# A change to a kernel

A Trainium2 kernel in raw Bass. Each change is traced through the code before it is run; then its result is given, and at the end why.

## The inputs

The reference program's inputs, by name, type and shape:

~~~text
x: float32 [6250, 256]
src: int32 [106250]
dst: int32 [106250]
L0_gnn_W1: float32 [256, 256]
L0_gnn_b1: float32 [256]
L0_gnn_W2: float32 [256, 256]
L0_gnn_b2: float32 [256]
L0_mix_W_qkv: float32 [256, 384]
L0_mix_W_out: float32 [128, 256]
L0_mix_b_out: float32 [256]
L0_ffn_W1: float32 [256, 1024]
L0_ffn_b1: float32 [1024]
L0_ffn_Wg: float32 [1024, 8]
L0_ffn_bg: float32 [8]
L0_ffn_Wd: float32 [8, 1024, 256]
L0_ffn_bd: float32 [8, 256]
L1_gnn_W_self: float32 [256, 256]
L1_gnn_W_neigh: float32 [256, 256]
L1_gnn_b: float32 [256]
L1_mix_w_qkv: float32 [256, 768]
L1_mix_b_qkv: float32 [768]
L1_mix_norm_g: float32 [256]
L1_mix_norm_b: float32 [256]
L1_mix_w_fc1: float32 [256, 768]
L1_mix_b_fc1: float32 [768]
L1_mix_w_fc2: float32 [768, 256]
L1_mix_b_fc2: float32 [256]
L1_ffn_sW1: float32 [256, 256]
L1_ffn_sb1: float32 [256]
L1_ffn_sW2: float32 [256, 128]
L1_ffn_sb2: float32 [128]
L1_ffn_sW3: float32 [128, 256]
L1_ffn_sb3: float32 [256]
L1_ffn_eW1: float32 [4, 256, 128]
L1_ffn_eb1: float32 [4, 128]
L1_ffn_eW2: float32 [4, 128, 64]
L1_ffn_eb2: float32 [4, 64]
L1_ffn_eW3: float32 [4, 64, 256]
L1_ffn_eb3: float32 [4, 256]
L1_ffn_gW: float32 [256, 4]
L1_ffn_gb: float32 [4]
~~~

## The kernel

This version passes the check below. Parts that the changes do not touch are left out, as marked.

~~~python
from contextlib import ExitStack
import concourse.bass as bass
from concourse import mybir
F32 = mybir.dt.float32
BF16 = mybir.dt.bfloat16
I32 = mybir.dt.int32
ALU = mybir.AluOpType
ACT = mybir.ActivationFunctionType
AX = mybir.AxisListType
P = 128
N = 6250
D = 256
E = 106250
T = -(-N // P)
LAST = N - (T - 1) * P
CH = -(-E // P)
CHR = 896
KC = CHR // P
PAD_DST = 8191
RING = 16
VIS = -(-(CH + T - 1) // RING) * RING
VI = VIS // RING
VC = CHR // P
# ... lines 24 to 29 stand in the diff
    def __init__(self, eng, sem, per=0):
        self.eng, self.sem, self.per, self.base, self.k = eng, sem, per, 0, 0
    def tile(self, t):
        assert self.k in (0, self.per)
        self.base, self.k = t * self.per, 0
        return self
    def __call__(self, ins):
        self.k += 1
        ins.then_inc(self.sem, 1)
        self.eng.wait_ge(self.sem, self.base + self.k)
class Step:
    def __init__(self, sem, depth=2):
        self.sem, self.depth = sem, depth
    def after(self, t):
# ... lines 44 to 60 stand in the diff
        def sb(name, shape, dt=F32):
            return ctx.enter_context(nc.sbuf_tensor(name, shape, dt))
        stage_sems = []
        def sem(name, keep=False):
            s = nc.alloc_semaphore(name=name)
            if not keep:
                stage_sems.append(s)
            return s
# ... lines 69 to 72 left out
        def dram(name, shape, dt=F32):
            return nc.dram_tensor(name, shape, dt, kind="Internal").ap()
        XN = sb("XN", [P, T * D])
        AR = sb("AR", [P, T * D + T * (D + 1)])
        ACC = AR[:, 0:T * D]
        KV = AR[:, T * D:T * (2 * D + 1)].rearrange("p (t c) -> p t c", c=D + 1)
        KVf = AR[:, T * D:T * (2 * D + 1)]
        R = AR[:, T * D:2 * T * D]
        WD = AR[:, 0:NE * HC * D]
        rows = sb("rows", [P, RING * D])
        wreg = sb("wreg", [P, 3600])
        work = sb("work", [P, 2048])
        mring = sb("mring", [P, 4 * P])
        idx_stage = sb("idx_stage", [P, RING], I32)
        src_idx = sb("src_idx", [P, CHR], I32)
        dst_rel = sb("dst_rel", [P, CHR])
        acc_at = sb("acc_at", [1, CHR], I32)
        ident = sb("ident", [P, P])
        iota = sb("iota", [P, P])
        bias_rows = sb("bias_rows", [P, 2 * D])
        stats = sb("stats", [P, 6])
        mv = sb("mv", [P, T, 6])
        rstd = sb("rstd", [P, T])
        nmr = sb("nmr", [P, T])
        dinv = sb("dinv", [P, T])
        invdeg = sb("invdeg", [P, T])
        deg = sb("deg", [P, T])
        newton = sb("newton", [P, 2 * T])
        gate = sb("gate", [P, T * NE])
        gtmp = sb("gtmp", [P, T * NE])
        gsml = sb("gsml", [P, 2 * T])
        ps = [ctx.enter_context(nc.psum_tensor(f"ps{b}", [P, 512], F32)) for b in range(8)]
# ... lines 105 to 111 stand in the diff
        s_m = sem("s_m", keep=True)
        s_st = sem("s_st", keep=True)
        s_go = sem("s_go", keep=True)
        s_g = [sem(f"s_g{u}", keep=True) for u in range(RING)]
        def bc(ap, parts=P):
            return ap.partition_broadcast(parts)
        def rsqrt(v, link, x, y, t, n):
            yi, ti = y.bitcast(I32), t.bitcast(I32)
            link(v.tensor_scalar(ti, x.bitcast(I32), 1, None, ALU.logical_shift_right))
            link(v.tensor_scalar(yi, ti, -1.0, MAGIC, ALU.mult, ALU.add))
            for _ in range(4):
                link(v.tensor_tensor(t, y, y, ALU.mult))
                link(v.tensor_tensor(t, t, x, ALU.mult))
                link(v.tensor_scalar(t, t, -0.5, 1.5, ALU.mult, ALU.add))
                link(v.tensor_tensor(y, y, t, ALU.mult))
        def row_stats(v, x, s_chain):
            with v.Fori(0, T) as i:
                v.bn_stats(mv[:, bass.ds(i, 1), :].rearrange("p t c -> p (t c)"), x[:, bass.ds(i * D, D)]).then_inc(s_chain, 1)
            v.wait_ge(s_chain, T)
        def norm_factors(v, link, var=newton[:, T:2 * T], tmp=newton[:, 0:T]):
# ... lines 132 to 146 left out
        ones = KVf[:, 7000:7000 + P]
# ... lines 148 to 151 left out
        with nc.Block() as block:
            s_x, s_e, s_sp, s_cst, s_iota = (sem(n) for n in ("x_in", "e_in", "e_pad", "consts", "iotas"))
            s_ef, s_et, s_oh, s_hm, s_dg = (sem(n) for n in ("ef", "et", "oh", "hm", "dg"))
            s_ds, s_tot, s_cv, s_vr, s_vf, s_vt = (sem(n) for n in ("ds", "tot", "cv", "vr", "vf", "vt"))
            s_at, s_ad, s_v0, s_lnf, s_xn, s_ve, s_sl = (sem(n) for n in ("at", "ad", "v0", "lnf", "xn0", "ve", "sl"))
# ... lines 157 to 181 left out
            def _(g):
# ... lines 183 to 190 left out
                g.affine_select(out=ident[:, :], in_=ident[:, :], compare_op=ALU.not_equal, fill=1.0, base=0,
                                pattern=[[-1, P]], channel_multiplier=1).then_inc(s_cst, 1)
# ... lines 193 to 197 left out
                for k in range(VC):
                    for a, pad in enumerate((src_pad, dst_pad)):
                        g.indirect_dma_start(out=e_i[:, a, k, :], out_offset=None, in_=pad,
                                             in_offset=bass.IndirectOffsetOnAxis(ap=newton[:, k:k + 1].bitcast(I32), axis=0)
                                             ).then_inc(s_vr, 16)
            @block.scalar
            def _(a):
                a.wait_ge(s_lnf, 1)
                with a.Fori(0, T) as i:
                    x = XN[:, bass.ds(i * D, D)]
                    a.activation(x, x, ACT.Identity, bias=nmr[:, bass.ds(i, 1)], scale=rstd[:, bass.ds(i, 1)]).then_inc(s_xn, 1)
# ... lines 209 to 233 left out
            def _(v):
# ... lines 235 to 268 left out
                tot, end, first, last, cnt, vend, dlt, junk = c
# ... lines 270 to 311 left out
        def col(t):
            return bass.ds(t * D, D)
        xrow = [work[:, b * D:(b + 1) * D] for b in range(2)]
        xT = [work[:, (2 + b) * D:(3 + b) * D] for b in range(2)]
        small = work[:, 1024:2048]
        bias_ps = ps[7]
        def load_bias(sp, dst, src, s):
            sp.dma_start(dst, src.partition_broadcast(P)).then_inc(s, 16)
        def start(eng, *steps):
            for step in steps:
                eng.sem_inc(step.sem, step.depth)
        def steps(prefix, names):
            return [Step(sem(prefix + n)) for n in names.split()]
# ... lines 325 to 335 left out
            def _(sp):
                sp.dma_start(w1kv[:, :, 0:D], A["L0_gnn_W1"].rearrange("(c p) n -> p c n", p=P)).then_inc(s_w, 16)
                sp.dma_start(w1kv[:, :, D:2 * D], A["L0_mix_W_qkv"][:, P:3 * P].rearrange("(c p) n -> p c n", p=P)).then_inc(s_w, 16)
                to_table(sp, 0, h, s_tab)
            @block.gpsimd
            def _(g):
                g.memset(KV[:, :, D:D + 1], 1.0).then_inc(s_one, 1)
# ... lines 343 to 396 left out
            def _(sp):
                sp.dma_start(wq, A["L0_mix_W_qkv"][:, 0:P].rearrange("(c p) n -> p c n", p=P)).then_inc(s_w, 16)
                sp.dma_start(wout, A["L0_mix_W_out"]).then_inc(s_w, 16)
                sp.dma_start(w2, A["L0_gnn_W2"].rearrange("(c p) n -> p c n", p=P)).then_inc(s_w, 16)
                sp.wait_ge(s_w, 48)
            @block.scalar
            def _(a):
                start(a, ex)
                def a_ex(t, b):
                    a.wait_ge(*sub.after(t))
                    a.wait_ge(*cx.room(t))
                    a.activation(erow[b], KV[:, bass.ds(t, 1), 0:P].rearrange("p t c -> p (t c)"), ACT.Exp).then_inc(ex.sem, 1)
                tiles(a, (a_ex, 0))
# ... lines 410 to 458 left out
        def aggregate(phase, tab, sync=None):
            with nc.Block() as block:
# ... lines 461 to 463 left out
                def _(a):
                    with a.Fori(0, VI) as i:
                        for q in range(RING // 4):
                            a.wait_ge(s_mm, (i + phase * VI) * RING + 4 * q + 4)
                            a.copy(idx_stage[:, 4 * q:4 * q + 4], src_idx[:, bass.ds(i * RING + 4 * q, 4)]).then_inc(s_st, 1)
                @block.gpsimd
                def _(g):
                    with g.Fori(0, VI) as i:
                        for q in range(RING // 4):
                            g.wait_ge(s_st, (i + phase * VI) * (RING // 4) + q + 1)
                            g.sem_inc(s_go, 1)
                            for u in range(4 * q, 4 * q + 4):
                                g.indirect_dma_start(out=rows[:, u * D:(u + 1) * D], out_offset=None, in_=tab,
                                                     in_offset=bass.IndirectOffsetOnAxis(ap=idx_stage[:, u:u + 1], axis=0)
                                                     ).then_inc(s_g[u], 16)
                @block.tensor
                def _(pe):
                    with pe.Fori(0, VI) as i:
                        turn = i + phase * VI
# ... lines 483 to 489 left out
                def _(v):
# ... lines 491 to 494 left out
                    def add(i, u):
                        at = v.value_load(acc_at[0:1, bass.ds(i * RING + u, 1)], min_val=0, max_val=(T - 1) * D)
# ... lines 497 to 518 left out
        s_z = sem("r_zero")
        with nc.Block() as block:
            @block.gpsimd
            def _(g):
                g.memset(R[:, (T - 1) * D:T * D], 0.0).then_inc(s_z, 1)
        aggregate(0, table[0], fetch_x)
        x1 = [small[:, b * D:(b + 1) * D] for b in range(2)]
        zt = [small[:, (2 + b) * D:(3 + b) * D] for b in range(2)]
        xT2 = [rows[:, b * 512:(b + 1) * 512] for b in range(2)]
        with nc.Block() as block:
            row, tp, xt, mm, z, w1, r, h, rb, wr = steps("b_", "row tp xt mm z x1 r h rb wr")
            s_tab, s_b = sem("b_tab"), sem("b_bias")
            @block.sync
            def _(sp):
                to_table(sp, 1, h, s_tab)
            @block.gpsimd
            def _(g):
                start(g, rb, wr)
                def g_rb(t, b):
                    g.tensor_tensor(R[:, col(t)], R[:, col(t)], b_row2, ALU.add).then_inc(rb.sem, 1)
                def g_wr(t, b):
                    g.wait_ge(*row.after(t))
                    g.wait_ge(*w1.after(t))
                    g.tensor_copy(XN[:, col(t)], x1[b]).then_inc(wr.sem, 1)
                tiles(g, (g_rb, 0), (g_wr, 1))
            @block.scalar
            def _(a):
                start(a, row, xt)
                def a_row(t, b):
# ... lines 548 to 555 left out
            def _(pe):
                start(pe, tp, mm)
                def p_tp(t, b):
# ... lines 559 to 565 left out
                def p_mm(t, b):
# ... lines 567 to 572 left out
                    pe.matmul(ps[2 + b][:, D:2 * D], xT2[b][:, 3 * P:4 * P], w2[:, 1, :], start=False, stop=True).then_inc(mm.sem, 1)
                tiles(pe, (p_tp, 0), (p_mm, 1))
            @block.vector
            def _(v):
# ... lines 577 to 579 left out
                def v_z(t, b):
                    v.wait_ge(*w1.room(t))
                    v.scalar_tensor_tensor(ps[4 + b][:, 0:D], ACC[:, col(t)], dinv[:, bass.ds(t, 1)], bias_ps[:, 0:D],
                                           ALU.mult, ALU.add).then_inc(z.sem, 1)
                def v_x1(t, b):
                    v.wait_ge(*z.after(t))
                    v.wait_ge(*tp.room(t))
                    v.wait_ge(*wr.room(t))
                    v.scalar_tensor_tensor(x1[b], ps[4 + b][:, 0:D], 0.0, XN[:, col(t)], ALU.max, ALU.add).then_inc(w1.sem, 1)
                def v_r(t, b):
                    v.wait_ge(*mm.after(t))
                    v.wait_ge(*rb.after(t))
                    v.tensor_tensor(R[:, col(t)], R[:, col(t)], ps[2 + b][:, 0:D], ALU.add).then_inc(r.sem, 1)
                def v_h(t, b):
                    v.wait_ge(*z.after(t))
                    v.tensor_scalar(ACC[:, col(t)], ps[2 + b][:, D:2 * D], dinv[:, bass.ds(t, 1)], None, ALU.mult).then_inc(h.sem, 1)
# ... lines 596 to 601 left out
        with nc.Block() as block:
# ... lines 603 to 605 left out
            def _(g):
                start(g, rx)
                def g_rx(t, b):
                    g.tensor_tensor(R[:, col(t)], R[:, col(t)], XN[:, col(t)], ALU.add).then_inc(rx.sem, 1)
                tiles(g, (g_rx, 0))
            @block.vector
            def _(v):
                start(v, z, xp)
                def v_z(t, b):
                    v.wait_ge(*xp.room(t))
                    v.scalar_tensor_tensor(ps[4 + b][:, 0:D], ACC[:, col(t)], dinv[:, bass.ds(t, 1)], b_row,
                                           ALU.mult, ALU.add).then_inc(z.sem, 1)
                def v_xp(t, b):
                    v.wait_ge(*z.after(t))
                    v.wait_ge(*rx.after(t))
                    v.scalar_tensor_tensor(XN[:, col(t)], ps[4 + b][:, 0:D], 0.0, R[:, col(t)], ALU.max, ALU.add).then_inc(xp.sem, 1)
                tiles(v, (v_z, 0), (v_xp, 1))
                v.wait_ge(*xp.after(T - 1))
# ... lines 624 to 682 stand in the diff
                    pe.transpose(ps[b][:, 0:P], xrow[b][:, 0:P], ident[:, :])
# ... lines 684 to 803 stand in the diff
                sp.dma_start(wns[:, :, 0:D], A["L1_gnn_W_neigh"].rearrange("(c p) n -> p c n", p=P)).then_inc(s_w, 16)
                sp.dma_start(wns[:, :, D:2 * D], A["L1_gnn_W_self"].rearrange("(c p) n -> p c n", p=P)).then_inc(s_w, 16)
                load_bias(sp, b_row, A["L1_gnn_b"], s_w)
                load_bias(sp, b_row2, A["L1_mix_b_fc2"], s_w)
                to_table(sp, 2, tb, s_tab)
# ... lines 809 to 814 stand in the diff
                g.tensor_tensor(b_row, b_row, b_row2, ALU.add).then_inc(s_bs, 1)
                g.wait_ge(s_bs, 1)
                def g_rb(t, b):
                    g.wait_ge(*r.after(t))
                    g.tensor_tensor(R[:, col(t)], R[:, col(t)], b_row, ALU.add).then_inc(rb.sem, 1)
                def g_wr(t, b):
                    g.tensor_copy(XN[:, col(t)], x3[b][:, 0:D]).then_inc(wr.sem, 1)
# ... lines 822 to 828 stand in the diff
                    a.wait_ge(*wr.room(t))
                    a.activation(x3[b][:, 0:D], XN[:, col(t)], ACT.Identity, bias=nmr[:, bass.ds(t, 1)],
                                 scale=rstd[:, bass.ds(t, 1)]).then_inc(row.sem, 1)
                tiles(a, (a_row, 0))
            @block.tensor
            def _(pe):
                start(pe, tp, mm)
                pe.wait_ge(s_w, 4 * 16)
                pe.wait_ge(s_one, 2)
                def p_tp(t, b):
                    pe.wait_ge(*row.after(t))
                    pe.wait_ge(*xt.room(t))
                    pe.transpose(ps[b][:, 0:P], x3[b][:, 0:P], ident[:, :])
                    pe.transpose(ps[b][:, P:D], x3[b][:, P:D], ident[:, :]).then_inc(tp.sem, 1)
                def p_mm(t, b):
                    first, last = (isinstance(t, int) and t == q for q in (0, T - 1))
                    n = LAST if last else P
                    for c in range(2):
                        pe.matmul(ps[5 + c][:, 0:D + 1], x3[b][0:n, c * P:(c + 1) * P], x3[b][0:n, :], start=first, stop=last,
                                  skip_group_check=True)
                    pe.wait_ge(*xt.after(t))
                    pe.wait_ge(*tb.room(t))
                    pe.wait_ge(*r.room(t))
                    pe.matmul(ps[2 + b][:, :], xT3[b][:, 0:P], wns[:, 0, :], start=True, stop=False)
                    pe.matmul(ps[2 + b][:, :], xT3[b][:, P:D], wns[:, 1, :], start=False, stop=True).then_inc(mm.sem, 1)
# ... lines 854 to 860 stand in the diff
                def v_xt(t, b):
                    v.wait_ge(*tp.after(t))
                    v.wait_ge(*mm.room(t))
                    v.tensor_copy(xT3[b], ps[b][:, 0:D]).then_inc(xt.sem, 1)
                def v_r(t, b):
                    v.wait_ge(*mm.after(t))
                    v.tensor_tensor(R[:, col(t)], XN[:, col(t)], ps[2 + b][:, D:2 * D], ALU.add).then_inc(r.sem, 1)
                def v_tb(t, b):
                    v.tensor_copy(ACC[:, col(t)], ps[2 + b][:, 0:D]).then_inc(tb.sem, 1)
                tiles(v, (v_xt, 0), (v_r, 0), (v_tb, 0))
        wqkv = rows[:, 0:1536].rearrange("p (c n) -> p c n", c=2)
        gram = rows[:, 1536:2048].rearrange("p (c n) -> p c n", c=2)
        t1 = rows[:, 2048:2560].rearrange("p (c n) -> p c n", c=2)
        wq1T = rows[:, 2560:3072].rearrange("p (c n) -> p c n", c=2)
        abd = rows[:, 3072:3328].rearrange("p (c n) -> p c n", c=2)
        abT = rows[:, 3328:3584].rearrange("p (c n) -> p c n", c=2)
        bqc = rows[:, 3584:3586]
# ... lines 878 to 890 left out
        with nc.Block() as block:
            s_w, s_v, s_p, s_a, s_z3 = (sem("i_" + n) for n in "w v p a z".split())
            @block.sync
            def _(sp):
                sp.dma_start(wqkv, A["L1_mix_w_qkv"].rearrange("(c p) n -> p c n", p=P)).then_inc(s_w, 16)
                sp.dma_start(bqkv, A["L1_mix_b_qkv"].rearrange("(a n) -> a n", a=1)).then_inc(s_w, 16)
                sp.dma_start(bqc, A["L1_mix_b_qkv"][0:D].rearrange("(c p) -> p c", p=P), allow_slow_non_contiguous=True).then_inc(s_w, 16)
                sp.dma_start(fc1, A["L1_mix_w_fc1"].rearrange("(c p) n -> p c n", p=P)).then_inc(s_w, 16)
                sp.dma_start(fc2, A["L1_mix_w_fc2"].rearrange("(k p) n -> p k n", p=P)).then_inc(s_w, 16)
                sp.dma_start(lng, A["L1_mix_norm_g"].rearrange("(c p) -> p c", p=P), allow_slow_non_contiguous=True).then_inc(s_w, 16)
                sp.dma_start(lnb, A["L1_mix_norm_b"].rearrange("(c p) -> p c", p=P), allow_slow_non_contiguous=True).then_inc(s_w, 16)
                sp.dma_start(fb1, A["L1_mix_b_fc1"].rearrange("(k p) -> p k", p=P), allow_slow_non_contiguous=True).then_inc(s_w, 16)
                sp.wait_ge(s_w, 8 * 16)
            @block.gpsimd
            def _(g):
                g.memset(ACC, 0.0).then_inc(s_z3, 1)
                g.memset(rows[:, 3072:3328], 0.0).then_inc(s_z3, 1)
                g.memset(nval, float(N)).then_inc(s_z3, 1)
            @block.scalar
            def _(a):
                a.wait_ge(s_v, 13)
                for c in range(2):
                    a.activation(att[:, c, :], att[:, c, :], ACT.Exp, bias=nmx[:, c:c + 1], scale=64.0 ** -0.5).then_inc(s_a, 1)
            @block.tensor
            def _(pe):
# ... lines 916 to 933 left out
                for m in range(2):
                    for c in range(2):
                        ins = pe.transpose(ps[4][:, m * D + c * P:m * D + (c + 1) * P], wqkv[:, c, m * P:(m + 1) * P], ident[:, :])
# ... lines 937 to 987 left out
        ht = [work[:, 1536 + b * D:1536 + (b + 1) * D] for b in range(2)]
# ... lines 989 to 991 left out
        with nc.Block() as block:
            row, xc, tp, xt, gm, y, ln, t2, hx, f1, gl, f2, o, ry = steps("j_", "row xc tp xt gm y ln t2 hx f1 gl f2 o ry")
            s_c = sem("j_chain")
# ... lines 995 to 1005 left out
            def _(a):
                start(a, row, hx, gl)
                def a_row(t, b):
                    a.wait_ge(*tp.room(t))
                    a.copy(xrow[b], XN[:, col(t)]).then_inc(row.sem, 1)
                def a_hx(t, b):
                    a.wait_ge(*t2.after(t))
                    a.wait_ge(*f1.room(t))
                    for c in range(2):
                        ins = a.activation(hT1[b][:, c * P:(c + 1) * P], ps[1][:, c * P:(c + 1) * P], ACT.Identity,
                                           bias=lnb[:, c:c + 1], scale=lng[:, c:c + 1])
                    ins.then_inc(hx.sem, 1)
                def a_gl(t, b):
                    a.wait_ge(*f1.after(t))
                    a.wait_ge(*f2.room(t))
                    for k in range(6):
                        ins = a.activation(uT[b][:, k * P:(k + 1) * P], ps[4 + 2 * b + k // 4][:, k % 4 * P:(k % 4 + 1) * P], ACT.Gelu,
                                           bias=fb1[:, k:k + 1])
# ... lines 1024 to 1026 left out
            def _(pe):
                start(pe, tp, gm, t2, f1, f2)
                def p_tp(t, b):
# ... lines 1030 to 1033 left out
                def p_gm(t, b):
                    pe.wait_ge(*xt.after(t))
                    pe.wait_ge(*y.after(t - 1))
                    for c in range(2):
                        ins = pe.matmul(ps[2][:, 0:D], xT[b][:, c * P:(c + 1) * P], g1[:, c, :], start=c == 0, stop=c == 1)
# ... lines 1039 to 1067 left out
                def v_y(t, b):
                    v.wait_ge(*gm.after(t))
                    v.wait_ge(*xc.after(t))
                    v.wait_ge(*ry.room(t))
                    v.tensor_tensor(yt[b], XN[:, col(t)], ps[2][:, 0:D], ALU.add).then_inc(y.sem, 1)
# ... lines 1073 to 1095 left out
            def _(sp):
                sp.dma_start(gw, A["L1_ffn_gW"].rearrange("(c p) n -> p c n", p=P)).then_inc(s_w9, 16)
                load_bias(sp, gbr, A["L1_ffn_gb"], s_w9)
                sp.wait_ge(s_w9, 32)
            @block.vector
            def _(v):
                with v.Fori(0, T) as i:
                    v.scalar_tensor_tensor(R[:, col(i)], ACC[:, col(i)], invdeg[:, bass.ds(i, 1)], R[:, col(i)], ALU.mult,
                                           ALU.add).then_inc(s_r, 1)
                v.wait_ge(s_r, T)
                row_stats(v, R, s_sl)
                norm_factors(v, Chain(v, s_n))
        NG = 4
# ... lines 1109 to 1112 left out
            def _(g):
                start(g, wr)
                def g_wr(t, b):
                    g.wait_ge(*xt.after(t))
                    g.tensor_copy(XN[:, col(t)], xT[b]).then_inc(wr.sem, 1)
                tiles(g, (g_wr, 0))
            @block.scalar
            def _(a):
                start(a, row)
                def a_row(t, b):
                    a.wait_ge(*tp.room(t))
                    a.activation(xrow[b], R[:, col(t)], ACT.Identity, bias=nmr[:, bass.ds(t, 1)],
                                 scale=rstd[:, bass.ds(t, 1)]).then_inc(row.sem, 1)
                tiles(a, (a_row, 0))
# ... lines 1127 to 1166 left out
            def _(g):
                g.memset(wreg[:, 2048:2560], 0.0).then_inc(s_z5, 1)
# ... lines 1169 to 1189 left out
            def _(a):
                a.wait_ge(s_v, 2)
                a.activation(lgt, lgt, ACT.Exp).then_inc(s_a, 1)
                a.wait_ge(s_v, 42)
                a.activation(rank, rank, ACT.Exp).then_inc(s_a, 1)
# ... lines 1195 to 1228 left out
        wst = [small[:, 8 * b:8 * b + NG + 1] for b in range(2)]
        wT = [small[0:NG + 1, 64 + b * P:64 + (b + 1) * P] for b in range(2)]
# ... lines 1231 to 1236 left out
            def _(sp):
                with sp.Fori(0, T - 1) as i:
                    sp.wait_ge(*ad.after(i))
                    sp.dma_start(out[bass.ds(i * P, P), :], R[:, bass.ds(i * D, D)]).then_inc(s_o, 16)
                sp.wait_ge(*ad.after(T - 1))
                sp.dma_start(out[(T - 1) * P:N, :], R[0:LAST, (T - 1) * D:T * D]).then_inc(s_o, 16)
                sp.wait_ge(s_o, T * 16)
# ... lines 1244 to 1339 left out
~~~

## The check

Each version is built for the chip and then run in the instruction-level simulator with its race detector on. The run must end, and the outputs must be finite and agree with the reference within bounds. A version can fail by a data race, a semaphore race, a deadlock, NaN or inf, wrong values, a read of memory that it has not written, or a refusal by the build. The simulator fills memory that was never written with NaN and refuses most reads of bytes that still belong to an earlier tile. The race detector takes semaphore waits and drains, with what follows from them, as order. Queue order serves between TensorE's matmuls and transposes, except in the row-tile case below; on another engine it does not order a compute instruction's write after an earlier compute instruction's read, whatever the distance. It also counts as data races, when nothing orders them, two engines on one PSUM bank and 32-partition quadrant, reads included; two matmuls from different row tiles of one tiling mode into one bank and quadrant; and two Pool instructions in which different Q7 cores both read or both write the same 16 partitions, the cores being counted from each operand's start partition. A wait on an engine's compute instruction covers its earlier compute instructions. Most reads of SBUF or PSUM bytes last written under another tensor's name are refused, padding included.

## Change 1, to the kernel above

~~~diff
--- before.py
+++ after.py
@@ -24,6 +24,11 @@
 HID = 1024
 NE = 8
 HC = HID // P
+REG = (T + 1) * P
+JUNK = NE * REG
+ZERO = JUNK + P
+BLK = (N + NE * (P - 1)) // P
+SPARE = ZERO + P
 EPS = 1e-5
 MAGIC = 1597463007.0
 class Chain:
@@ -44,17 +49,18 @@
         return self.sem, t + 1 + self.depth
     def room(self, t):
         return self.sem, t + 1
-def tiles(eng, *parts):
+def tiles(eng, *parts, n=T):
     def turn(t, parity):
         for part, lag in parts:
-            if not isinstance(t, int) or 0 <= t - lag < T:
+            if not isinstance(t, int) or 0 <= t - lag < n:
                 part(t - lag, (parity + lag) % 2)
-    for t in range(3):
+    head = 3 + (n - 5) % 2
+    for t in range(head):
         turn(t, t % 2)
-    with eng.Fori(0, (T - 5) // 2) as i:
-        turn(2 * i + 3, 1)
-        turn(2 * i + 4, 0)
-    for t in range(T - 2, T + max(lag for _, lag in parts)):
+    with eng.Fori(0, (n - 2 - head) // 2) as i:
+        turn(2 * i + head, head % 2)
+        turn(2 * i + head + 1, (head + 1) % 2)
+    for t in range(n - 2, n + max(lag for _, lag in parts)):
         turn(t, t % 2)
 def build(nc, A, out):
     with ExitStack() as ctx:
@@ -105,7 +111,11 @@
         table = [dram(f"table{n}", [T * P, D]) for n in range(3)]
         src_pad, dst_pad = dram("src_pad", [CHR, P], I32), dram("dst_pad", [CHR, P], I32)
         at_dram = dram("at_dram", [CHR], I32)
-        h_spill = dram("h_spill", [T, P, HID])
+        h_sorted = dram("h_sorted", [SPARE, HID])
+        y_sorted = dram("y_sorted", [SPARE + BLK * P, D])
+        pos_all = sb("pos_all", [P, T], I32)
+        prob = sb("prob", [P, T])
+        pos_stage = sb("pos_stage", [P, 2], I32)
         s_pool0 = sem("s_pool0", keep=True)
         s_mm = sem("s_mm", keep=True)
         s_ac = sem("s_ac", keep=True)
@@ -624,59 +634,78 @@
                 row_stats(v, XN, s_sl)
                 norm_factors(v, Chain(v, s_n))
         ff1 = wreg[:, 0:2048].rearrange("p (c n) -> p c n", c=2)
-        wg = wreg[:, 2048:2048 + HC * NE].rearrange("p (k n) -> p k n", n=NE)
-        hb = wreg[:, 2112:2112 + HC]
-        bgr = wreg[:, 2120:2120 + NE]
-        i8 = wreg[:, 2128:2128 + NE]
-        bd = wreg[0:NE, 2304:2304 + D]
-        hT = [rows[:, b * HID:(b + 1) * HID] for b in range(2)]
-        hL = [rows[:, (2 + b) * HID:(3 + b) * HID] for b in range(2)]
+        b1row = wreg[:, 2048:2048 + HID]
+        wg = wreg[:, 3072:3072 + HC * NE].rearrange("p (k n) -> p k n", n=NE)
+        bgr, i8 = wreg[:, 3136:3144], wreg[:, 3144:3152]
+        ltri = wreg[:, 3152:3152 + P]
+        ones = wreg[:, 3280:3280 + P]
+        valid, junk_row = wreg[:, 3408:3408 + T], wreg[:, 3457:3457 + T]
+        cnt = wreg[:, 3506:3514]
+        pcol = wreg[:, 3514:3515]
+        hr = [rows[:, b * HID:(b + 1) * HID] for b in range(2)]
+        hT = [rows[:, (2 + b) * HID:(3 + b) * HID] for b in range(2)]
+        l8, key, sel, rnk = ([small[:, 64 * q + 8 * b:64 * q + 8 * b + 8] for b in range(2)] for q in range(4))
+        m1x, km, pos = ([small[:, 256 + 2 * q + b:257 + 2 * q + b] for b in range(2)] for q in range(3))
         s_wd = sem("s_wd")
+        bdtab = AR[:, NE * HC * D:NE * HC * D + NE * D]
         gate3 = gate[:, :].rearrange("p (t e) -> p t e", e=NE)
-        gtmp3 = gtmp[:, :].rearrange("p (t e) -> p t e", e=NE)
-        with nc.Block() as block:
-            row, tp, xt, mm, gl, lg, lc = steps("f_", "row tp xt mm gl lg lc")
-            s_w, s_sp, s_v, s_a = sem("f_w"), [sem("f_sp0"), sem("f_sp1")], sem("f_v"), sem("f_a")
+        with nc.Block() as block:
+            row, tp, xt, mm, hb, gl, t8, ht, lg, sl, pf, ps_ = steps("f_", "row tp xt mm hb gl t8 ht lg sl pf pos")
+            s_w, s_sc, s_c1, s_c2, s_k, s_kc = sem("f_w"), [sem("f_sc0"), sem("f_sc1")], sem("f_c1"), sem("f_c2"), sem("f_k"), sem("f_kc")
             @block.sync
             def _(sp):
                 sp.dma_start(ff1, A["L0_ffn_W1"].rearrange("(c p) n -> p c n", p=P)).then_inc(s_w, 16)
                 sp.dma_start(wg, A["L0_ffn_Wg"].rearrange("(k p) n -> p k n", p=P)).then_inc(s_w, 16)
-                sp.dma_start(hb, A["L0_ffn_b1"].rearrange("(k p) -> p k", p=P), allow_slow_non_contiguous=True).then_inc(s_w, 16)
+                load_bias(sp, b1row, A["L0_ffn_b1"], s_w)
                 load_bias(sp, bgr, A["L0_ffn_bg"], s_w)
-                sp.dma_start(bd, A["L0_ffn_bd"]).then_inc(s_w, 16)
-                sp.wait_ge(s_w, 5 * 16)
+                sp.wait_ge(s_w, 4 * 16)
                 for e in range(NE):
                     sp.dma_start(WD[:, e * HC * D:(e + 1) * HC * D].rearrange("p (k n) -> p k n", n=D),
                                  A["L0_ffn_Wd"][e].rearrange("(k p) n -> p k n", p=P)).then_inc(s_wd, 16)
-                for b in range(2):
-                    sp.sem_inc(s_sp[b], 16)
-                def s_h(t, b):
-                    sp.wait_ge(*gl.after(t))
-                    sp.dma_start(h_spill[bass.ds(t, 1)].rearrange("t p n -> (t p) n"), hT[b]).then_inc(s_sp[b], 16)
-                tiles(sp, (s_h, 0))
-                sp.wait_ge(s_sp[0], 16 * 26)
-                sp.wait_ge(s_sp[1], 16 * 25)
+                load_bias(sp, bdtab, A["L0_ffn_bd"].rearrange("e n -> (e n)"), s_wd)
+            @block.gpsimd
+            def _(g):
+                g.memset(ltri, 1.0).then_inc(s_k, 1)
+                g.memset(ones, 1.0).then_inc(s_k, 1)
+                g.memset(valid, 1.0).then_inc(s_k, 1)
+                g.memset(junk_row, 0.0).then_inc(s_k, 1)
+                g.iota(idx_stage[:, 0:1], pattern=[[0, 1]], base=0, channel_multiplier=1).then_inc(s_k, 1)
+                g.iota(idx_stage[:, 8:16], pattern=[[REG, NE]], base=0, channel_multiplier=0).then_inc(s_k, 1)
+                g.wait_ge(s_k, 6)
+                g.affine_select(out=ltri, in_=ltri, compare_op=ALU.is_gt, fill=0.0, base=0, pattern=[[1, P]],
+                                channel_multiplier=-1).then_inc(s_k, 1)
+                g.affine_select(out=valid[:, T - 1:T], in_=valid[:, T - 1:T], compare_op=ALU.is_gt, fill=0.0, base=LAST,
+                                pattern=[[0, 1]], channel_multiplier=-1).then_inc(s_k, 1)
+                def g_sc(t, b):
+                    g.wait_ge(*ps_.after(t))
+                    g.wait_ge(*gl.after(t))
+                    g.sem_inc(s_go, 1)
+                    g.indirect_dma_start(out=h_sorted, out_offset=bass.IndirectOffsetOnAxis(ap=pos_stage[:, b:b + 1], axis=0),
+                                         in_=hr[b], in_offset=None).then_inc(s_sc[b], 16)
+                tiles(g, (g_sc, 0))
+                g.wait_ge(s_sc[0], 16 * 25)
+                g.wait_ge(s_sc[1], 16 * 24)
             @block.scalar
             def _(a):
-                start(a, row, gl)
-                a.wait_ge(s_w, 5 * 16)
+                start(a, row, gl, ht)
                 def a_row(t, b):
                     a.wait_ge(*tp.room(t))
                     a.activation(xrow[b], XN[:, col(t)], ACT.Identity, bias=nmr[:, bass.ds(t, 1)],
                                  scale=rstd[:, bass.ds(t, 1)]).then_inc(row.sem, 1)
                 def a_gl(t, b):
-                    a.wait_ge(*mm.after(t))
+                    a.wait_ge(*hb.after(t))
+                    a.activation(hr[b], hr[b], ACT.Gelu).then_inc(gl.sem, 1)
+                def a_ht(t, b):
+                    a.wait_ge(*t8.after(t))
                     a.wait_ge(*lg.room(t))
-                    a.wait_ge(s_sp[b], 8 * (t - b) + 16)
-                    for k in range(HC):
-                        ins = a.activation(hT[b][:, k * P:(k + 1) * P], ps[2 + 2 * b + k // 4][:, k % 4 * P:(k % 4 + 1) * P],
-                                           ACT.Gelu, bias=hb[:, k:k + 1])
-                    ins.then_inc(gl.sem, 1)
-                tiles(a, (a_row, 0), (a_gl, 1))
+                    a.copy(hT[b][:, 0:512], ps[6][:, :])
+                    a.copy(hT[b][:, 512:1024], ps[7][:, :]).then_inc(ht.sem, 1)
+                tiles(a, (a_row, 0), (a_gl, 1), (a_ht, 2))
             @block.tensor
             def _(pe):
-                start(pe, tp, mm, lg)
-                pe.wait_ge(s_w, 5 * 16)
+                start(pe, tp, mm, t8, lg, pf)
+                pe.wait_ge(s_w, 4 * 16)
+                pe.wait_ge(s_k, 8)
                 def p_tp(t, b):
                     pe.wait_ge(*row.after(t))
                     pe.wait_ge(*xt.room(t))
@@ -684,120 +713,221 @@
                     pe.transpose(ps[b][:, P:D], xrow[b][:, P:D], ident[:, :]).then_inc(tp.sem, 1)
                 def p_mm(t, b):
                     pe.wait_ge(*xt.after(t))
-                    pe.wait_ge(*gl.room(t))
+                    pe.wait_ge(*hb.after(t - 1))
+                    for c in range(2):
+                        for h in range(2):
+                            ins = pe.matmul(ps[2 + h][:, :], xT[b][:, c * P:(c + 1) * P], ff1[:, c, h * 512:(h + 1) * 512],
+                                            start=c == 0, stop=c == 1)
+                    ins.then_inc(mm.sem, 1)
+                def p_t8(t, b):
+                    pe.wait_ge(*gl.after(t))
+                    pe.wait_ge(*ht.after(t - 1))
                     for k in range(HC):
-                        o = ps[2 + 2 * b + k // 4][:, k % 4 * P:(k % 4 + 1) * P]
-                        for c in range(2):
-                            ins = pe.matmul(o, ff1[:, c, k * P:(k + 1) * P], xT[b][:, c * P:(c + 1) * P], start=c == 0, stop=c == 1)
-                    ins.then_inc(mm.sem, 1)
+                        ins = pe.transpose(ps[6 + k // 4][:, k % 4 * P:(k % 4 + 1) * P], hr[b][:, k * P:(k + 1) * P], ident[:, :])
+                    ins.then_inc(t8.sem, 1)
                 def p_lg(t, b):
-                    pe.wait_ge(*gl.after(t))
-                    pe.wait_ge(*lc.room(t))
+                    pe.wait_ge(*ht.after(t))
+                    pe.wait_ge(*sl.after(t - 1))
                     for k in range(HC):
-                        ins = pe.matmul(ps[6 + b][:, 0:NE], hT[b][:, k * P:(k + 1) * P], wg[:, k, :], start=k == 0, stop=k == HC - 1)
+                        ins = pe.matmul(ps[4][:, 0:NE], hT[b][:, k * P:(k + 1) * P], wg[:, k, :], start=k == 0, stop=k == HC - 1)
                     ins.then_inc(lg.sem, 1)
-                tiles(pe, (p_tp, 0), (p_mm, 0), (p_lg, 1))
+                def p_pf(t, b):
+                    pe.wait_ge(*sl.after(t))
+                    pe.wait_ge(*ps_.after(t - 1))
+                    pe.matmul(ps[5][:, 0:NE], ltri, sel[b], start=True, stop=True)
+                    pe.matmul(ps[5][:, NE:2 * NE], ones, sel[b], start=True, stop=True).then_inc(pf.sem, 1)
+                tiles(pe, (p_tp, 0), (p_pf, 3), (p_mm, 1), (p_t8, 2), (p_lg, 2))
             @block.vector
             def _(v):
-                start(v, xt, lc)
-                v.wait_ge(s_w, 5 * 16)
+                start(v, xt, hb, sl, ps_)
+                link = Chain(v, s_kc)
+                v.wait_ge(s_w, 4 * 16)
+                v.wait_ge(s_k, 8)
+                link(v.tensor_copy(pcol, idx_stage[:, 0:1]))
+                link(v.tensor_copy(cnt, idx_stage[:, 8:16]))
+                link(v.tensor_scalar(i8, iota[:, 0:NE], -1.0, float(NE), ALU.mult, ALU.add))
+                link(v.tensor_scalar(junk_row, valid, -1.0, 1.0, ALU.mult, ALU.add))
+                link(v.tensor_scalar(pos[0], pcol, float(JUNK), None, ALU.add))
+                link(v.tensor_scalar(junk_row, junk_row, pos[0], None, ALU.mult))
+                c1, c2 = Chain(v, s_c1, 5), Chain(v, s_c2, 4)
                 def v_xt(t, b):
                     v.wait_ge(*tp.after(t))
                     v.wait_ge(*mm.room(t))
                     v.tensor_copy(xT[b], ps[b][:, 0:D]).then_inc(xt.sem, 1)
-                def v_lc(t, b):
+                def v_hb(t, b):
+                    v.wait_ge(*mm.after(t))
+                    v.wait_ge(*t8.room(t))
+                    if not isinstance(t, int) or t >= 2:
+                        v.wait_ge(s_sc[b], 8 * (t - b))
+                    v.tensor_tensor(hr[b][:, 0:512], ps[2][:, :], b1row[:, 0:512], ALU.add)
+                    v.tensor_tensor(hr[b][:, 512:1024], ps[3][:, :], b1row[:, 512:1024], ALU.add).then_inc(hb.sem, 1)
+                def v_sl(t, b):
+                    c1.tile(t)
                     v.wait_ge(*lg.after(t))
-                    v.tensor_tensor(gate[:, bass.ds(t * NE, NE)], ps[6 + b][:, 0:NE], bgr, ALU.add).then_inc(lc.sem, 1)
-                tiles(v, (v_xt, 0), (v_lc, 1))
+                    v.wait_ge(*pf.room(t))
+                    c1(v.tensor_tensor(l8[b], ps[4][:, 0:NE], bgr, ALU.add))
+                    c1(v.tensor_copy(gate[:, bass.ds(t * NE, NE)], l8[b]))
+                    c1(v.tensor_reduce(m1x[b], l8[b], AX.X, ALU.max))
+                    c1(v.scalar_tensor_tensor(key[b], l8[b], m1x[b], i8, ALU.is_equal, ALU.mult))
+                    c1(v.tensor_reduce(km[b], key[b], AX.X, ALU.max))
+                    v.tensor_scalar(sel[b], key[b], km[b], valid[:, bass.ds(t, 1)], ALU.is_equal, ALU.mult).then_inc(sl.sem, 1)
+                def v_pos(t, b):
+                    c2.tile(t)
+                    v.wait_ge(*pf.after(t))
+                    if not isinstance(t, int) or t >= 2:
+                        v.wait_ge(s_sc[b], 8 * (t - b))
+                    c2(v.tensor_tensor(rnk[b], ps[5][:, 0:NE], cnt, ALU.add))
+                    c2(v.scalar_tensor_tensor(key[b], rnk[b], 1.0, sel[b], ALU.mult, ALU.mult, accum_out=pos[b]))
+                    c2(v.tensor_tensor(cnt, cnt, ps[5][:, NE:2 * NE], ALU.add))
+                    c2(v.tensor_scalar(pos_stage[:, b:b + 1], pos[b], junk_row[:, bass.ds(t, 1)], None, ALU.add))
+                    v.tensor_copy(pos_all[:, bass.ds(t, 1)], pos_stage[:, b:b + 1]).then_inc(ps_.sem, 1)
+                tiles(v, (v_xt, 0), (v_pos, 3), (v_hb, 1), (v_sl, 2))
         def wide(x, n):
             return x.unsqueeze(2).broadcast_to([P, T, n])
-        with nc.Block() as block:
-            s_v, s_a = sem("g_v"), sem("g_a")
+        zrow = rows[:, 0:HID]
+        tail_i = idx_stage[:, 0:NE]
+        ecol = small[:, 600:664]
+        bt = [ecol[:, 8 * q:8 * q + 8] for q in range(4)]
+        bcol = [ecol[:, 32 + q:33 + q] for q in range(8)]
+        btab = [rows[0:1, 3 * HID + q * P:3 * HID + q * P + P].bitcast(I32) for q in range(4)]
+        with nc.Block() as block:
+            s_v, s_a, s_ti, s_z, s_zt, s_bt, s_bp = (sem("g_" + n) for n in "v a ti z zt bt bp".split())
             mxg, sm = gsml[:, 0:T], gsml[:, T:2 * T]
+            @block.sync
+            def _(sp):
+                sp.wait_ge(s_z, 1)
+                sp.dma_start(h_sorted[ZERO:ZERO + P, :], zrow).then_inc(s_zt, 16)
+                sp.wait_ge(s_zt, 16)
+            @block.gpsimd
+            def _(g):
+                g.memset(zrow, 0.0).then_inc(s_z, 1)
+                g.wait_ge(s_z, 1)
+                g.wait_ge(s_ti, 1)
+                for e in range(NE):
+                    g.indirect_dma_start(out=h_sorted, out_offset=bass.IndirectOffsetOnAxis(ap=tail_i[:, e:e + 1], axis=0),
+                                         in_=zrow, in_offset=None).then_inc(s_bt, 16)
+                g.wait_ge(s_bt, NE * 16)
             @block.scalar
             def _(a):
-                a.wait_ge(s_v, 3)
+                a.wait_ge(s_a, 1)
                 a.activation(gate[:, :], gate[:, :], ACT.Exp).then_inc(s_a, 1)
+            @block.tensor
+            def _(pe):
+                pe.wait_ge(s_bp, 1)
+                for q in range(4):
+                    pe.transpose(ps[0][0:1, q * P:(q + 1) * P], bcol[4 + q], ident[:, :]).then_inc(s_bp, 1)
             @block.vector
             def _(v):
                 link = Chain(v, s_v)
-                link(v.tensor_scalar(i8, iota[:, 0:NE], -1.0, float(NE), ALU.mult, ALU.add))
+                link(v.tensor_scalar(tail_i, cnt, pcol, None, ALU.add))
+                v.sem_inc(s_ti, 1)
                 link(v.tensor_reduce(mxg, gate3, AX.X, ALU.max))
                 link(v.tensor_tensor(gate3, gate3, wide(mxg, NE), ALU.subtract))
-                v.wait_ge(s_a, 1)
+                v.sem_inc(s_a, 1)
+                nb, end, st, jk = bt
+                nbi = nb.bitcast(I32)
+                link(v.tensor_scalar(nb, iota[:, 0:NE], -float(REG), float(P - 1), ALU.mult, ALU.add))
+                link(v.tensor_tensor(nb, nb, cnt, ALU.add))
+                link(v.tensor_copy(nbi, nb))
+                link(v.tensor_scalar(nbi, nbi, 7, None, ALU.arith_shift_right))
+                link(v.tensor_copy(jk, nbi))
+                link(v.tensor_copy(nb, jk))
+                link(v.tensor_tensor_scan(end, ones[:, 0:NE], nb, 0.0, ALU.mult, ALU.add))
+                link(v.tensor_tensor(st, end, nb, ALU.subtract))
+                eb, sb_, rw, ok, hoff, yoff, eoff, doff = bcol
+                link(v.tensor_scalar(jk, end, pcol, 0.0, ALU.is_le, ALU.add, accum_out=eb))
+                link(v.scalar_tensor_tensor(jk, iota[:, 0:NE], eb, st, ALU.is_equal, ALU.mult, accum_out=sb_))
+                link(v.tensor_tensor(rw, pcol, sb_, ALU.subtract))
+                link(v.tensor_scalar(rw, rw, float(P), None, ALU.mult))
+                link(v.scalar_tensor_tensor(rw, eb, float(REG), rw, ALU.mult, ALU.add))
+                link(v.tensor_scalar(ok, eb, float(NE), None, ALU.is_lt))
+                link(v.tensor_scalar(rw, rw, ok, None, ALU.mult))
+                link(v.tensor_scalar(ok, ok, -1.0, 1.0, ALU.mult, ALU.add))
+                link(v.scalar_tensor_tensor(hoff, ok, float(ZERO), rw, ALU.mult, ALU.add))
+                link(v.tensor_scalar(yoff, pcol, float(P), float(SPARE), ALU.mult, ALU.add))
+                link(v.scalar_tensor_tensor(yoff, yoff, ok, rw, ALU.mult, ALU.add))
+                link(v.tensor_scalar(eb, eb, NE - 1.0, None, ALU.min))
+                link(v.tensor_scalar(eoff, eb, float(HC * D), None, ALU.mult))
+                link(v.tensor_scalar(doff, eb, float(D), None, ALU.mult))
+                v.sem_inc(s_bp, 1)
+                v.wait_ge(s_bp, 5)
+                for q in range(4):
+                    link(v.tensor_copy(btab[q], ps[0][0:1, q * P:(q + 1) * P]))
+                v.wait_ge(s_a, 2)
                 link(v.tensor_reduce(sm, gate3, AX.X, ALU.add))
-                link(v.reciprocal(sm, sm))
-                link(v.tensor_tensor(gate3, gate3, wide(sm, NE), ALU.mult))
-                link(v.tensor_reduce(mxg, gate3, AX.X, ALU.max))
-                link(v.tensor_tensor(gtmp3, gate3, wide(mxg, NE), ALU.is_equal))
-                link(v.tensor_tensor(gtmp3, gtmp3, i8.unsqueeze(1).broadcast_to([P, T, NE]), ALU.mult))
-                link(v.tensor_reduce(mxg, gtmp3, AX.X, ALU.max))
-                link(v.tensor_tensor(gtmp3, gtmp3, wide(mxg, NE), ALU.is_equal))
-                link(v.tensor_tensor(gate3, gate3, gtmp3, ALU.mult))
-        wst = [small[:, b * NE:(b + 1) * NE] for b in range(2)]
-        wT = [small[0:NE, 64 + b * P:64 + (b + 1) * P] for b in range(2)]
-        with nc.Block() as block:
-            wc, wt, wtc, bm, ax = steps("e_", "wc wt wtc bm ax")
+                link(v.reciprocal(prob[:, :], sm))
+        hoff, yoff, eoff, doff = btab
+        hL = [rows[:, b * HID:(b + 1) * HID] for b in range(2)]
+        bT = [(rows[:, 2 * HID:3 * HID], work[:, 0:HID])[b] for b in range(2)]
+        yb = [small[:, b * D:(b + 1) * D] for b in range(2)]
+        with nc.Block() as block:
+            t8, c1, c2, ex, y = steps("e_", "t8 c1 c2 ex y")
             s_hl = [sem("e_h0"), sem("e_h1")]
-            dn, ad = Step(sem("e_down"), 4), Step(sem("e_added"), 4)
-            s_c = sem("e_chain")
+            s_ys = [sem("e_y0"), sem("e_y1")]
             @block.sync
             def _(sp):
                 def s_h(t, b):
-                    sp.wait_ge(*bm.room(t))
-                    sp.dma_start(hL[b], h_spill[bass.ds(t, 1)].rearrange("t p n -> (t p) n")).then_inc(s_hl[b], 16)
-                tiles(sp, (s_h, 0))
+                    at = sp.value_load(hoff[0:1, bass.ds(t, 1)], min_val=0, max_val=ZERO)
+                    sp.wait_ge(*t8.room(t))
+                    sp.dma_start(hL[b], h_sorted[bass.ds(at, P), :]).then_inc(s_hl[b], 16)
+                def s_y(t, b):
+                    at = sp.value_load(yoff[0:1, bass.ds(t, 1)], min_val=0, max_val=SPARE + (BLK - 1) * P)
+                    sp.wait_ge(*y.after(t))
+                    sp.dma_start(y_sorted[bass.ds(at, P), :], yb[b]).then_inc(s_ys[b], 16)
+                tiles(sp, (s_h, 0), (s_y, 2), n=BLK)
+                for b in range(2):
+                    sp.wait_ge(s_ys[b], 16 * (BLK // 2))
+            @block.scalar
+            def _(a):
+                start(a, c2)
+                def a_c(t, b):
+                    a.wait_ge(*t8.after(t))
+                    a.wait_ge(*ex.room(t))
+                    a.copy(bT[b][:, 512:1024], ps[2 * b + 1][:, :]).then_inc(c2.sem, 1)
+                tiles(a, (a_c, 0), n=BLK)
             @block.tensor
             def _(pe):
-                start(pe, wt, bm, dn)
-                pe.wait_ge(s_wd, NE * 16)
-                def p_w(t, b):
-                    pe.wait_ge(*wc.after(t))
-                    pe.wait_ge(*wtc.room(t))
-                    pe.transpose(ps[4 + b][0:NE, 0:P], wst[b], ident[:, :]).then_inc(wt.sem, 1)
-                def p_e(t, b):
+                start(pe, t8, ex)
+                pe.wait_ge(s_wd, (NE + 1) * 16)
+                def p_t8(t, b):
                     pe.wait_ge(s_hl[b], 8 * (t - b) + 16)
-                    for q in range(NE // 2):
-                        pe.wait_ge(*ad.room(4 * t + q))
-                        for e in (2 * q, 2 * q + 1):
-                            for k in range(HC):
-                                ins = pe.matmul(ps[q][:, e % 2 * D:(e % 2 + 1) * D], hL[b][:, k * P:(k + 1) * P],
-                                                WD[:, (e * HC + k) * D:(e * HC + k + 1) * D], start=k == 0, stop=k == HC - 1)
-                        ins.then_inc(dn.sem, 1)
-                    pe.wait_ge(*wtc.after(t))
-                    pe.wait_ge(*ax.room(t))
-                    pe.matmul(ps[6 + b][:, 0:D], wT[b], bd, start=True, stop=True).then_inc(bm.sem, 1)
-                tiles(pe, (p_w, 0), (p_e, 0))
+                    pe.wait_ge(*c1.room(t))
+                    pe.wait_ge(*c2.room(t))
+                    for k in range(HC):
+                        ins = pe.transpose(ps[2 * b + k // 4][:, k % 4 * P:(k % 4 + 1) * P], hL[b][:, k * P:(k + 1) * P], ident[:, :])
+                    ins.then_inc(t8.sem, 1)
+                def p_ex(t, b):
+                    at = pe.value_load(eoff[0:1, bass.ds(t, 1)], min_val=0, max_val=(NE - 1) * HC * D)
+                    pe.wait_ge(*c1.after(t))
+                    pe.wait_ge(*c2.after(t))
+                    pe.wait_ge(*y.room(t))
+                    for k in range(HC):
+                        ins = pe.matmul(ps[4 + b][:, 0:D], bT[b][:, k * P:(k + 1) * P], WD[:, bass.ds(at + k * D, D)],
+                                        start=k == 0, stop=k == HC - 1)
+                    ins.then_inc(ex.sem, 1)
+                tiles(pe, (p_t8, 0), (p_ex, 1), n=BLK)
             @block.vector
             def _(v):
-                start(v, wc, wtc, ad, ax)
-                chain = Chain(v, s_c, NE + 1)
-                def v_wc(t, b):
-                    v.wait_ge(*wt.room(t))
-                    v.tensor_copy(wst[b], gate[:, bass.ds(t * NE, NE)]).then_inc(wc.sem, 1)
-                def v_wtc(t, b):
-                    v.wait_ge(*wt.after(t))
-                    v.wait_ge(*bm.room(t))
-                    v.tensor_copy(wT[b], ps[4 + b][0:NE, 0:P]).then_inc(wtc.sem, 1)
-                def v_add(t, b):
-                    chain.tile(t)
-                    x = XN[:, col(t)]
-                    for q in range(NE // 2):
-                        v.wait_ge(*dn.after(4 * t + q))
-                        for e in (2 * q, 2 * q + 1):
-                            chain(v.scalar_tensor_tensor(x, ps[q][:, e % 2 * D:(e % 2 + 1) * D], gate[:, bass.ds(t * NE + e, 1)], x,
-                                                         ALU.mult, ALU.add))
-                        v.sem_inc(ad.sem, 1)
-                    v.wait_ge(*bm.after(t))
-                    chain(v.tensor_tensor(x, x, ps[6 + b][:, 0:D], ALU.add))
-                    v.sem_inc(ax.sem, 1)
-                tiles(v, (v_wc, 0), (v_wtc, 0), (v_add, 0))
+                start(v, c1, y)
+                def v_c(t, b):
+                    v.wait_ge(*t8.after(t))
+                    v.wait_ge(*ex.room(t))
+                    v.tensor_copy(bT[b][:, 0:512], ps[2 * b][:, :]).then_inc(c1.sem, 1)
+                def v_y(t, b):
+                    at = v.value_load(doff[0:1, bass.ds(t, 1)], min_val=0, max_val=(NE - 1) * D)
+                    v.wait_ge(*ex.after(t))
+                    if not isinstance(t, int) or t >= 2:
+                        v.wait_ge(s_ys[b], 8 * (t - b))
+                    v.tensor_tensor(yb[b], ps[4 + b][:, 0:D], bdtab[:, bass.ds(at, D)], ALU.add).then_inc(y.sem, 1)
+                tiles(v, (v_c, 0), (v_y, 1), n=BLK)
         retire_sems()
         wns = wreg[:, 0:1024].rearrange("p (c n) -> p c n", c=2)
+        yg = [rows[:, b * D:(b + 1) * D] for b in range(2)]
         x3 = [work[:, b * (D + 1):(b + 1) * (D + 1)] for b in range(2)]
         xT3 = [small[:, b * D:(b + 1) * D] for b in range(2)]
         with nc.Block() as block:
-            row, tp, xt, mm, tb, r, rb, wr = steps("h_", "row tp xt mm tb r rb wr")
+            row, tp, xt, mm, tb, r, rb, wr, pc, ya = steps("h_", "row tp xt mm tb r rb wr pc ya")
+            s_yg = [sem("h_yg0"), sem("h_yg1")]
             s_w, s_sl, s_n, s_nf, s_one, s_tab, s_bs = (sem("h_" + n) for n in "w sl n nf one tab bs".split())
             @block.sync
             def _(sp):
@@ -809,6 +939,12 @@
             @block.gpsimd
             def _(g):
                 start(g, rb, wr)
+                def g_y(t, b):
+                    g.wait_ge(*pc.after(t))
+                    g.sem_inc(s_go, 1)
+                    g.indirect_dma_start(out=yg[b], out_offset=None, in_=y_sorted,
+                                         in_offset=bass.IndirectOffsetOnAxis(ap=pos_stage[:, b:b + 1], axis=0)).then_inc(s_yg[b], 16)
+                tiles(g, (g_y, 0))
                 for b in range(2):
                     g.memset(x3[b][:, D:D + 1], 1.0).then_inc(s_one, 1)
                 g.wait_ge(s_w, 4 * 16)
@@ -822,7 +958,11 @@
                 tiles(g, (g_rb, 0), (g_wr, 0))
             @block.scalar
             def _(a):
-                start(a, row)
+                start(a, row, pc)
+                def a_pc(t, b):
+                    a.wait_ge(*ya.room(t))
+                    a.copy(pos_stage[:, b:b + 1], pos_all[:, bass.ds(t, 1)]).then_inc(pc.sem, 1)
+                tiles(a, (a_pc, 0))
                 a.wait_ge(s_nf, 1)
                 def a_row(t, b):
                     a.wait_ge(*mm.room(t))
@@ -854,7 +994,12 @@
                 tiles(pe, (p_tp, 0), (p_mm, 0))
             @block.vector
             def _(v):
-                start(v, xt, r, tb)
+                start(v, xt, r, tb, ya)
+                def v_ya(t, b):
+                    v.wait_ge(s_yg[b], 8 * (t - b) + 16)
+                    v.scalar_tensor_tensor(XN[:, col(t)], yg[b], prob[:, bass.ds(t, 1)], XN[:, col(t)], ALU.mult, ALU.add).then_inc(ya.sem, 1)
+                tiles(v, (v_ya, 0))
+                v.wait_ge(*ya.after(T - 1))
                 row_stats(v, XN, s_sl)
                 norm_factors(v, Chain(v, s_n))
                 v.sem_inc(s_nf, 1)
~~~

### Trace

1. Hunks in order.
   - Constants: REG = 50·128 = 6400, JUNK = 51200, ZERO = 51328, BLK = 7266 // 128 = 56, SPARE = 51456.
   - `tiles` gains `n` and a computed head.
   - `h_spill` is replaced by `h_sorted` [51456, 1024], `y_sorted` [58624, 256], `pos_all`, `prob` and `pos_stage`.
   - Block f: token-major hidden rows `hr`, routing, and a scatter into `h_sorted`; PSUM banks 0 to 7.
   - Block g: zero tails, block tables `btab` through ps[0], and `prob`.
   - Block e: 56 expert blocks read from `h_sorted` and written to `y_sorted`; banks 0 to 5.
   - Block h: a gather from `y_sorted` and an addition into `XN` before the row statistics.

2. Does `tiles` cover every turn once? For n=49, head = 3 + 44%2 = 3 and the Fori has 22 trips, turns 3 to 46; the tail starts at 47. For n=56, head = 3 + 51%2 = 4 and 25 trips give turns 4 to 53; the tail starts at 54. With lag 3, turn 3 is tile 0 with parity (1+3)%2 = 0. Coverage and parity both hold.

3. Block f, deadlock question. At turn k, PE runs tp(k), pf(k-3), mm(k-1), t8(k-2), lg(k-2). Vector runs xt(k), pos(k-3), hb(k-1), sl(k-2). Scalar runs row(k), gl(k-1), ht(k-2).
   - pf(k-3) needs sl(k-3), from Vector's previous turn.
   - hb(k-1) needs mm(k-1), t8(k-3) and scatter k-3. That scatter needs pos(k-3), which Vector issues earlier in the same turn.
   - t8(k-2) needs gl(k-2), from Scalar's previous turn.
   - lg(k-2) needs ht(k-2), which follows gl(k-1) and therefore mm(k-1), issued earlier on PE.

   No cycle appears. For tile 0, `ps_.after(-1)` is 2, met by `start`.

4. Block f, banks and slots.
   - ps[2] and ps[3] are rewritten after `hb.after(t - 1)`, ps[4] after `sl.after(t - 1)`, ps[5] after `ps_.after(t - 1)`, and ps[6] and ps[7] after `ht.after(t - 1)`.
   - `hr[b]` is overwritten after `t8.room(t)` and `s_sc[b] >= 8*(t-b)`. At t=2 that is 16, one finished scatter; at t=48 it is 384, all 24 earlier even ones.
   - The final waits, 16·25 and 16·24, match 25 even and 24 odd tiles.
   - `c1` makes 5 calls against per=5, and `c2` makes 4 against 4.
   - `key[b]` in `v_pos` follows `pf.after(t)`, which follows the `sel` instruction that read it.

   Nothing is left open among these.

5. Positions. `ltri` keeps column > partition, so as the stationary operand it gives the exclusive count. `cnt` starts at e·6400. The chosen position is the sum of `rnk * sel`. For t=48, `valid` keeps 106-p > 0, so partitions 106 to 127 have sel = 0 and junk_row = 51200+p. Their positions are 51306 to 51327, below ZERO. The same numbers go into `pos_all` for every partition.

6. Do scatters collide in DRAM? Of consecutive scatters only 47 and 48 can be in flight together, but each valid token has its own rank and tile 48 alone uses the junk rows. The bytes are disjoint. Tail writes at cnt[e]+p reach at most e·6400+6250+127, inside the region, and follow the f-block waits on `s_sc`. By real addresses no race is shown.

7. Block g. `s_a` goes 1 (Vector) then 2 (Scalar). `s_bp` goes 1, then 5 after four transposes. `nb` is the count plus 127 shifted right by 7, and the scan gives inclusive ends. Used block q gets rw = (q - start)·128 + e·6400. An unused one gets hoff = ZERO and yoff = SPARE + 128·q, at most SPARE + 55·128, equal to `max_val`. The ZERO rows are written by `sp.dma_start(h_sorted[ZERO:ZERO + P, :], zrow)`. `btab`, at columns 3072 to 3583 of `rows`, is clear of `zrow`.

8. Block e. `hL[b]` is refilled after `t8.room(t)` and read after 8·(t-b)+16. Banks 2b and 2b+1 are rewritten after both copies of t-2. `yb[b]` is rewritten after `s_ys[b] >= 8*(t-b)`, and both final waits are 16·28. Vector reads `bdtab` only after `ex.after(t)`, and PE had waited `(NE + 1) * 16` on `s_wd`. `bT[0]` ends at column 3072, where `btab` begins. This block's order closes.

9. Who writes each row of `y_sorted` before block h reads it? The only writer is `sp.dma_start(y_sorted[bass.ds(at, P), :], yb[b])`. Its starts are rw inside an expert region, or SPARE + 128·q. The highest expert row lies below 8·6400 = 51200, and the lowest spare row is 51456. Rows 51200 to 51455 receive no write. The name is new, so no older code can have filled them.

10. Who reads those rows? `g_y` gathers `in_=y_sorted` with all 128 offsets of `pos_stage[:, b:b + 1]`, copied from `pos_all`. For tiles 0 to 47 every offset is an expert row covered by a used block. For tile 48, b=0, partitions 106 to 127 carry 51306 to 51327, in the unwritten gap. `h_sorted` did receive junk rows at those numbers; `y_sorted` did not.

11. Is the gathered value masked? `v_ya` runs `scalar_tensor_tensor(XN[:, col(t)], yg[b], prob..., XN[:, col(t)], ALU.mult, ALU.add)` on all 128 partitions. There is no `valid` factor, and a multiply would not remove NaN anyway. XN rows 106 to 127 of tile 48 become NaN. `row_stats(v, XN, s_sl)` reads them, and `norm_factors` and `a_row` follow. The Gram matmuls use `n = LAST`, but `pe.transpose(ps[b][:, 0:P], x3[b][:, 0:P], ident[:, :])` takes all rows. The Trainium skill describes a PE transpose as a matmul with an identity. Whether the padding spreads to good rows there is not needed: NaN has already entered a Vector computation.

12. The rest of block h: `pos_stage[b]` and `yg[b]` are reused after `ya.room(t)`, and the row statistics wait on `ya.after(T - 1)`. Order is sound. The new SBUF tensors add only a few hundred bytes per partition.

13. Weighing. One fault is certain whatever the routing: 22 padding rows gathered from the unwritten gap of `y_sorted` and used in arithmetic. Its cause is an unwritten DRAM read, but it should surface as NaN in `yg` and `XN`, since never-written memory holds NaN. No earlier race or deadlock was found. The forecast is NaN on the way, with an uninitialised-read report the nearest alternative.

Verdict before the run: it produces NaN or inf (chance of passing: 14 in 100).

### Result

The version produced NaN or inf.

~~~text
NonfiniteError: y_sorted has 5632 nan elements, 17.1875% of the runs that the gather moves
~~~

## Trying a fix

Steps 9 to 11 found it. The 5632 NaN elements are 22 padding rows times 256 columns, out of 128·256 = 32768 moved for tile 48, or 17.1875%. Rows 51306 to 51327 of `y_sorted` need finite contents before block h; zeroing the junk range in block g leaves the routing alone.

~~~diff
--- before.py
+++ after.py
@@ -798,5 +798,6 @@
                 sp.wait_ge(s_z, 1)
                 sp.dma_start(h_sorted[ZERO:ZERO + P, :], zrow).then_inc(s_zt, 16)
-                sp.wait_ge(s_zt, 16)
+                sp.dma_start(y_sorted[JUNK:JUNK + P, :], zrow[:, 0:D]).then_inc(s_zt, 16)
+                sp.wait_ge(s_zt, 2 * 16)
             @block.gpsimd
             def _(g):
~~~

The new DMA writes rows 51200 to 51327, which include all 22 gathered padding rows, and block g waits for both transfers at 32. No expert or spare block touches that range, so nothing overwrites it or races with it. Padding then adds zero to `XN`. The source is already guarded by `s_z`, and no storage is added. The main risk is a race or a value error later in block h that the early stop hid. Chance of passing: 82 in 100.

The patched version passed the check.

The run confirms that writing the junk rows of `y_sorted` was enough and that the early stop hid no second failure; the patched version was not run on a chip. The patch cures the fault. It adds one DMA: 128 rows are zeroed where 22 are gathered, and sync waits for that transfer before block g ends. The patched run met no other gather from unwritten rows; the lines that write the tables for `aggregate` are left out, so the print alone does not show this.

## Why change 1 failed

The deciding rule is the check's: memory that was never written holds NaN. It applies to every row that a gather moves, whether or not the row's result is wanted. The old kernel spilled and reloaded full 128-partition tiles through `h_spill`, with no token gather, so padding tokens had a writer too.

Nothing in the code fixes what the unwritten rows would hold on a chip. The Gram matmuls stop at `LAST`, but the transposes take all partitions; no run shows whether a NaN there reaches good rows, so harm on a chip is unclear.

The trace in hindsight. Steps 9 and 10 decided it, and they hold. Step 13's expectation that the fault "should surface as NaN in `yg` and `XN`" missed the place: the check stopped on `y_sorted`, at what the gather moves, before `v_ya` used it. Step 11's path through `XN` was therefore not run, and the result leaves open whether NaN in padding rows would reach good rows. No race or deadlock was reported before the gather. The patched version keeps block f's order and block e's semaphores unchanged and passed.

To carry over. When a change routes padding rows to junk positions in one scattered buffer and reuses those positions to gather from a second buffer, check that every row the gather names in the second buffer has a writer, junk rows included.
